# A change to a kernel

A Trainium2 kernel in Tile. Each change is traced through the code before it is run; then its result is given, and at the end why.

## The inputs

From the reference program:

~~~python
kernel_name = 'mk_gnn_preln_d1_gnn_r8_98e71b'
_drawn_inputs = setup_inputs
def setup_inputs(seed: int=0):
    np.random.seed(seed)
    _w = jnp.asarray
    def _rec_inputs():
        import jax
        import jax.numpy as jnp
        _gk = jax.random.key(seed)
        x = -0.0005121 + 1.001 * jax.random.normal(jax.random.fold_in(_gk, 1), (12500, 64), jnp.float32)
        _s = jax.random.randint(jax.random.fold_in(_gk, 2), (100000,), 0, 12500, jnp.int32)
        _d = jax.random.randint(jax.random.fold_in(_gk, 3), (100000,), 0, 12500, jnp.int32)
        _loop = jnp.arange(12500, dtype=jnp.int32)
        src = jnp.concatenate([_s, _d, _loop])
        dst = jnp.concatenate([_d, _s, _loop])
        _o = jnp.argsort(dst, stable=True)
        src = src[_o]
        dst = dst[_o]
        edge_weight1 = jax.random.uniform(jax.random.fold_in(_gk, 12), (212500, 1), jnp.float32, 0.0, 0.999999)
        return (x, src, dst, edge_weight1)
    x, src, dst, edge_weight1 = _rec_inputs()
    def _L0_gnn_setup():
        import jax, jax.numpy as jnp
        import numpy as np
        N_NODES = 6250
        N_EDGES = 100000
        NODE_NF = 64
        HIDDEN_NF = 128
        def _linear_params(key, fan_in, fan_out):
            kw, kb = jax.random.split(key)
            bound = 1.0 / np.sqrt(fan_in)
            W = jax.random.uniform(kw, (fan_in, fan_out), minval=-bound, maxval=bound, dtype=jnp.float32)
            b = jax.random.uniform(kb, (fan_out,), minval=-bound, maxval=bound, dtype=jnp.float32)
            return (W, b)
        key = jax.random.key(seed)
        ks = jax.random.split(key, 8)
        h = jax.random.normal(ks[0], (N_NODES, NODE_NF), dtype=jnp.float32)
        row = jax.random.randint(ks[1], (N_EDGES,), 0, N_NODES)
        col = jax.random.randint(ks[2], (N_EDGES,), 0, N_NODES)
        dist = jax.random.uniform(ks[3], (N_EDGES, 1), dtype=jnp.float32)
        eW1, eb1 = _linear_params(ks[4], 2 * NODE_NF + 1, HIDDEN_NF)
        eW2, eb2 = _linear_params(ks[5], HIDDEN_NF, HIDDEN_NF)
        nW1, nb1 = _linear_params(ks[6], HIDDEN_NF + NODE_NF, HIDDEN_NF)
        nW2, nb2 = _linear_params(ks[7], HIDDEN_NF, NODE_NF)
        return {'h': h, 'row': row, 'col': col, 'dist': dist, 'eW1': eW1, 'eb1': eb1, 'eW2': eW2, 'eb2': eb2, 'nW1': nW1, 'nb1': nb1, 'nW2': nW2, 'nb2': nb2}
    _L0_gnn_all = _L0_gnn_setup()
    _L0_gnn_in = {k: v for k, v in _L0_gnn_all.items() if k in ('eW1', 'eb1', 'eW2', 'eb2', 'nW1', 'nb1', 'nW2', 'nb2')}
    del _L0_gnn_all
    return {'x': x, 'src': src, 'dst': dst, 'edge_weight1': edge_weight1, 'L0_gnn_eW1': _L0_gnn_in['eW1'], 'L0_gnn_eb1': _L0_gnn_in['eb1'], 'L0_gnn_eW2': _L0_gnn_in['eW2'], 'L0_gnn_eb2': _L0_gnn_in['eb2'], 'L0_gnn_nW1': _L0_gnn_in['nW1'], 'L0_gnn_nb1': _L0_gnn_in['nb1'], 'L0_gnn_nW2': _L0_gnn_in['nW2'], 'L0_gnn_nb2': _L0_gnn_in['nb2']}
def setup_inputs(seed=0):
    import zlib
    import numpy as np
    out = dict(_drawn_inputs(seed))
    spreads = {}
    factors = {'edge_weight1': 43.543, 'L0_gnn_eb1': 2.706, 'L0_gnn_nb1': 4.602}
    for name, (base, spread) in spreads.items():
        noise = np.random.default_rng([zlib.crc32(name.encode()), seed]).standard_normal(out[name].shape)
        drawn = base * np.exp(spread * noise) if base else spread * noise
        out[name] = jnp.asarray(drawn.astype(out[name].dtype))
    for name, factor in factors.items():
        out[name] = (out[name] * factor).astype(out[name].dtype)
    return out
~~~

## The kernel

This version passes the check below. Parts that the changes do not touch are left out, as marked.

~~~python
import itertools
from contextlib import ExitStack
import concourse.bass as bass
import concourse.tile as tile
from concourse import mybir
from concourse._compat import with_exitstack
from concourse.masks import make_identity
F32 = mybir.dt.float32
F32R = mybir.dt.float32r
F16 = mybir.dt.float16
BF16 = mybir.dt.bfloat16
I32 = mybir.dt.int32
AF = mybir.ActivationFunctionType
OP = mybir.AluOpType
AX = mybir.AxisListType
PSUM = bass.MemoryType.PSUM
DRAM = bass.MemoryType.DRAM
P = 128
L = 125
# ... lines 20 to 26 left out
TB = BLK // P
PAIR = 2 * BLK
G = 4
W = 144
EPS = 1e-5
LEVELS = [(1, 18, 0), (1, 32, 0), (2, 57, 32), (2, 79, 96), (2, 100, 96), (2, 121, 128), (1, 133, 64), (1, 144, 64)]
LEVELS += [(1, 158, 32), (1, 168, 64), (1, 178, 96), (1, 188, 96), (1, 199, 64), (1, 208, 96)]
ENDS = [P * sum(n for n, _, _ in LEVELS[: w + 1]) for w in range(len(LEVELS))]
SURE = [end - spare for end, (_, _, spare) in zip(ENDS, LEVELS)]
# ... lines 36 to 48 left out
def tile_gnn(ctx: ExitStack, tc: tile.TileContext, x, src, dst, ew, eW1, eb1, eW2, eb2, nW1, nb1, nW2, nb2, out):
    nc = tc.nc
    N, D = x.shape
    H = eW2.shape[0]
    E = src.shape[0]
    assert D == 64 and H == P and N % L == 0
    NB = N // L
# ... lines 56 to 59 left out
    assert LEVELS[-1][1] == -(-E // BLK) and PAD < BLK and PAD % FEW == 0 and (-PAD) % HALF >= FEW
    const = ctx.enter_context(tc.tile_pool(name="const", bufs=1))
    dram = ctx.enter_context(tc.tile_pool(name="dram", bufs=1, space=DRAM))
    q = dram.tile([(NB * CAP + 1) * P, W], F32, name="q")
    zeros = const.tile([ZP, P * G * W // ZP], F32, name="zeros")
    nc.gpsimd.memset(zeros, 0.0)
    quads = q[: NB * ROWS, :].rearrange("(b s) w -> b (s w)", s=G * ROWS)
    fills = [
        (w, B, r)
        for w, (_, _, spare) in enumerate(LEVELS)
        for r in range(SURE[w], ENDS[w], P)
        for B in range(0, NB // G, ZB)
    ]
    ready_at = {w: FILL0 + FILL_EACH * i + FILL_LATE for i, (w, _, _) in enumerate(fills)}
    filled = {w: [] for w in ready_at}
    def fill(w, B, r):
        part = quads[B : B + ZB, r * G * W : min(r + P, ENDS[w]) * G * W].rearrange("b (r n) -> r b n", r=ZP)
        i = nc.scalar.dma_start(part, zeros[:, None, : part.shape[-1]].to_broadcast(list(part.shape))).ins
        for group in ("rows", "loads"):
            tc.declare_no_dep(i, group=group, reason="rows of ranks that lie before the empty slots")
        tc.add_to_no_dep_group(f"fills{w}", i)
        filled[w].append(i.name)
    def rows16(dma, to, of):
        for part in (slice(0, 112), slice(112, L)):
# ... lines 84 to 88 left out
    fp = feeding.enter_context(tc.tile_pool(name="fp", bufs=3, side="right"))
    fp1 = feeding.enter_context(tc.tile_pool(name="fp1", bufs=1, side="right"))
    lp = listing.enter_context(tc.tile_pool(name="lists", bufs=1, side="right"))
    xss = [fp1.tile([P, CH, D], F32, name=f"xs{i}") for i in range(3)]
    x0 = lp.tile([P, NE, D], F32, name="x0")
    srcR = lp.tile([NP, PAIR], I32, name="srcR")
    NT = -(-NP // HB)
    dstR = lp.tile([P, NT, 2, HALF], I32, name="dstR")
    firstR = lp.tile([P, NT], I32, name="firstR")
# ... lines 98 to 106 left out
    ones = const.tile([1, P], F32, name="ones")
    nc.vector.memset(ones, 1.0)
    warm = const.tile([1, 1], F32, name="warm")
# ... lines 110 to 115 left out
    nc.scalar.dma_start(three[0:2, :], rows_of(eW1[2 * D : 2 * D + 1, :], 2))
# ... lines 117 to 132 left out
    at = HB + NP - 1 - (NT - 1) * HB
# ... lines 134 to 137 left out
    ident = const.tile([P, P], F32, name="ident")
    make_identity(nc, ident)
    identb = const.tile([P, P], BF16, name="identb")
    nc.vector.tensor_copy(identb, ident)
    part_i = const.tile([P, 1], I32, name="part_i")
    nc.gpsimd.iota(part_i, pattern=[[0, 1]], base=0, channel_multiplier=1)
    part = const.tile([P, 1], F32, name="part")
    nc.vector.tensor_copy(part, part_i)
    part1 = const.tile([P, 1], F32, name="part1")
    nc.vector.tensor_scalar(part1, part, 1.0, None, op0=OP.add)
    nodes_i = const.tile([P, L], I32, name="nodes_i")
    nc.gpsimd.iota(nodes_i, pattern=[[1, L]], base=1, channel_multiplier=0)
    nodes1 = const.tile([P, L], F32, name="nodes1")
    nc.vector.tensor_copy(nodes1, nodes_i)
    diff = const.tile([P, P], I32, name="diff")
    nc.gpsimd.iota(diff, pattern=[[1, P]], base=0, channel_multiplier=-1)
    w1 = const.tile([P, 2, H], F32, name="w1")
    w1n = const.tile([P, H], F32, name="w1n")
# ... lines 156 to 161 stand in the diff
    nc.vector.scalar_tensor_tensor(same, plus, -float(HB), part, op0=OP.mult, op1=OP.add)
    row = const.tile([P, 2], F32, name="row")
    nc.vector.tensor_copy(row[:, 0:1], same)
    nc.vector.tensor_scalar(row[:, 1:2], plus, float(STEP), None, op0=OP.mult)
    nc.vector.tensor_scalar(plus, same, float(WL + 2), None, op0=OP.is_equal)
    nc.vector.scalar_tensor_tensor(same, plus, -1e6, same, op0=OP.mult, op1=OP.add)
    extras = [const.tile([P, 2, HALF], F32, name=f"extra{i}") for i in range(2)]
    for extra in extras:
        nc.vector.tensor_copy(extra, plus[:, :, None].to_broadcast([P, 2, HALF]))
    before = const.tile([P, P], BF16, name="before")
    nc.vector.tensor_scalar(before, diff, 0.5, float(G), op0=OP.is_gt, op1=OP.mult)
    since = const.tile([P, P], BF16, name="since")
    nc.vector.tensor_scalar(since, diff, 0.5, float(G), op0=OP.is_lt, op1=OP.mult)
    earlier = const.tile([P, TB, TB], BF16, name="earlier")
# ... lines 176 to 178 left out
    none = const.tile([P, NB], BF16, name="none")
    nc.vector.memset(none, 0.0)
    bad = const.tile([P, 2], F32, name="bad")
    nc.vector.memset(bad, 0.0)
    ta = dram.tile([P * NB, 2 * H], F32, name="ta")
    tb = dram.tile([P * NB, 2 * H], F32, name="tb")
    ews = dram.tile([2, NP, 2, 2, HALF], F32, name="ews")
    rowsD = const.tile([P, NT, 2, HALF], BF16, name="rowsD")
    tb0 = dram.tile([P * NE, 2 * H], F32, name="tb0")
    tb00 = dram.tile([P * G, 2 * H], F32, name="tb00")
    ta_buckets, tb_buckets = (t.rearrange("(l b) f -> l b f", b=NB) for t in (ta, tb))
    def product(s, hr, ps, tag, to):
        abs_ = []
        for a in range(2):
            half = slice(a * D, (a + 1) * D)
            ab = ps.tile([P, G // 2, H], F32, name="ab", tag=tag)
            for i in range(G // 2):
                nc.tensor.matmul(ab[:, i], hr[half, i, :], w1[half, s, :], start=True, stop=True)
            abs_.append(ab)
        to = to.rearrange("l (i a) k h -> l a k i h", a=2)
        for a in range(2):
            nc.scalar.copy(halves(to[:, a, 0]), abs_[a])
# ... lines 201 to 207 stand in the diff
    NW = 3
    wins = [const.tile([P, 2, 2, 2, H], F32, name=f"win{i}") for i in range(NW)]
    sels = [const.tile([P, P], BF16, name=f"sel{i}") for i in range(NW)]
    for win in wins:
        nc.vector.memset(win, 0.0)
    def last_rows_of(win):
        for a in range(2):
            at = a * HB + WL
            for g in range(2):
                nc.gpsimd.dma_start(win[at : at + 3, g, a], three2)
    for xs in xss:
        nc.gpsimd.memset(xs, 0.0)
    w2 = const.tile([P, H], F32, name="w2")
    w1g = const.tile([P, H], F32, name="w1g")
    w2n = const.tile([P, D], F32, name="w2n")
    nb1c = const.tile([P, 1], F32, name="nb1c")
    nb2b = const.tile([P, D], F32, name="nb2b")
    b2f = const.tile([P, G, H], F32, name="b2f")
    eb2r = b2f[0:1, 0, :]
    def later_weights():
        nc.gpsimd.dma_start(b2f[0:1], bass.AP(tensor=eb2.tensor, offset=eb2.offset, ap=[[0, 1], [0, G], [1, H]]))
        nc.gpsimd.dma_start(w2, eW2)
        nc.gpsimd.dma_start(w1g, nW1[D:, :])
        nc.gpsimd.dma_start(w2n, nW2)
        nc.gpsimd.dma_start(nb1c, bass.AP(tensor=nb1.tensor, offset=nb1.offset, ap=[[1, P], [1, 1]]))
        nc.gpsimd.dma_start(nb2b, rows_of(nb2, P))
        for a in range(2):
            nc.gpsimd.dma_start(w1n[a * D : (a + 1) * D, :], nW1[:D, :])
    out_rows = out.rearrange("(l b) d -> l b d", b=NB)
    def nodes_in(B, sb):
        b = B * G
# ... lines 239 to 265 stand in the diff
    ld = ctx.enter_context(tc.tile_pool(name="ld", bufs=3))
    wk = ctx.enter_context(tc.tile_pool(name="wk", bufs=2))
    cnt = ctx.enter_context(tc.tile_pool(name="cnt", bufs=1))
    qsp = ctx.enter_context(tc.tile_pool(name="qs", bufs=8))
    top = ctx.enter_context(tc.tile_pool(name="to", bufs=6))
    with ExitStack() as work:
        mm = work.enter_context(tc.tile_pool(name="mm", bufs=4, space=PSUM))
        p2p = work.enter_context(tc.tile_pool(name="p2", bufs=2, space=PSUM))
        sgp = work.enter_context(tc.tile_pool(name="sg", bufs=1, space=PSUM))
        work.enter_context(
            tc.manual_schedule(
# ... lines 277 to 285 stand in the diff
        nc.vector.tensor_scalar(zone, nodes1[:, :NB], -(0.5 + G / 2), 1.0 / G, op0=OP.add, op1=OP.mult)
        nc.vector.tensor_scalar(zone, zone, float(3 * 2**22), None, op0=OP.add)
        nc.vector.tensor_scalar(zone, zone, -float(3 * 2**22), None, op0=OP.add)
        nc.vector.scalar_tensor_tensor(zone, zone, float(ROWS * G - G), numbers, op0=OP.mult, op1=OP.add)
        nc.vector.tensor_copy(upto, zone)
        blk, lists, ranked, summed = {}, {}, {}, {}
        nblocks = -(-E // BLK)
        needed = [min(w for w, (_, end, _) in enumerate(LEVELS) if s < end) for s in range(nblocks)]
        def load_rows(s):
            if s < nblocks:
                p, g = s // 2, s % 2
                if s == 0:
# ... lines 298 to 306 left out
        def spread(s):
            if s < nblocks:
                p, g = s // 2, s % 2
                bc = mm.tile([P, HALF], F32, name="bc", tag="mm")
                nc.tensor.matmul(bc, sels[p % NW], rowsD[:, p // HB, g], start=True, stop=True)
                lists[s] = bc
        def load(s):
            if s < nblocks:
# ... lines 315 to 320 left out
                if g == 0:
                    of = identb[:, p % HB :: HB][:, :, None].to_broadcast([P, 2, HB])
                    nc.scalar.copy(sels[p % NW].rearrange("p (a m) -> p a m", a=2), of)
# ... lines 324 to 331 left out
        def count(s):
            if s >= nblocks:
                return
            for _ in before_count.pop(s, ()):
# ... lines 336 to 338 left out
            def picked():
                bc = lists.pop(s)
                nc.vector.scalar_tensor_tensor(halves(pick), bc, same, extras[p % 2][:, g], op0=OP.is_equal, op1=OP.add)
# ... lines 342 to 345 left out
            if n < BLK:
                nc.vector.memset(oh, 0.0)
                shape.append([n % P, 1, n // P])
            for k, m, at in shape:
                if k * m:
                    nc.vector.tensor_tensor(
                        oh[:k, at : at + m],
                        numbers[:k, None, :].to_broadcast([k, m, NB]),
                        mine[:k, at : at + m, None].to_broadcast([k, m, NB]),
                        op=OP.is_equal,
                    )
            each = wk.tile([P, NB], BF16, name="each")
            with nc.allow_low_precision("whole numbers up to eight"):
                nc.vector.tensor_reduce(each, oh.rearrange("p t b -> p b t"), AX.X, OP.add)
            spread(s)
            yield
            if s:
                counted(s - 1)
            nc.tensor.matmul(upto, before, each, start=False, stop=True, skip_group_check=True)
# ... lines 365 to 369 left out
            wide = [P, TB, TB]
            nc.vector.tensor_tensor(
                alike, mine[:, :, None].to_broadcast(wide), mine[:, None, :].to_broadcast(wide), op=OP.is_equal
            )
            nc.vector.tensor_tensor(terms[:, :, NB:], alike, earlier, op=OP.mult)
            yield
            nc.vector.tensor_tensor(terms[:, :, :NB], oh, upto[:, None, :].to_broadcast([P, TB, NB]), op=OP.mult)
            rank = wk.tile([P, TB], F32, name="rank")
            nc.vector.tensor_reduce(rank, terms, AX.X, OP.add)
            to = top.tile([P, TB], I32, name="to")
# ... lines 380 to 383 left out
            yield
        def counted(s):
            nc.tensor.matmul(upto, since, summed.pop(s), start=False, stop=True, skip_group_check=True)
            limits = [(SURE[w] + 0.1, OP.is_gt) for w in ready_at if s + 1 == ready_at[w]]
            closed = s + 1 == nblocks or needed[s + 1] != needed[s]
            if closed:
                limits.append((SURE[needed[s]] - 0.1, OP.is_lt))
            if s + 1 == nblocks:
                limits.append((ROWS + 0.1, OP.is_gt))
            for limit, op in limits:
                u = wk.tile([1, NB + 1], F32, name="u")
                nc.vector.tensor_tensor(u[:, :NB], upto[:1], zone[:1], op=OP.subtract)
                nc.vector.tensor_scalar(u[:, :NB], u[:, :NB], float(G * limit), None, op0=op)
                nc.vector.tensor_reduce(u[:, NB:], u[:, :NB], AX.X, OP.max)
# ... lines 398 to 403 stand in the diff
            n = min(BLK, E - s * BLK)
            nt = -(-n // P)
            two = [2 if G + t < nt else 1 for t in range(min(G, nt))]
            to = ranked.pop(s)
            places = locE[:, g * TB : (g + 1) * TB, p].rearrange("p (a i t) -> p i t a", a=2, i=2)
            for i in range(2):
                mine = [(t, k) for t, k in enumerate(two) if t // 2 == i]
                qp = mm.tile([P, 2, 2, H], F32, name="qp", tag="mm")
                for t, k in mine:
                    for v in range(2):
                        nc.tensor.matmul(
                            qp[:, t % 2, :k],
# ... lines 416 to 421 left out
                same = [(slice(0, 2), 2)] if mine == [(2 * i, 2), (2 * i + 1, 2)] else [
                    (slice(t % 2, t % 2 + 1), k) for t, k in mine
                ]
                for ts, k in same:
                    nc.scalar.copy(qs[:, ts, :k, :H], qp[:, ts, :k, :])
                for ts, k in same:
                    at = places[:, i, ts, :k]
                    nc.scalar.copy(qs[:, ts, :k, H:], at[:, :, :, None].to_broadcast(list(at.shape) + [W - H]))
                for a in range(2):
                    for t in range(2 * i, 2 * i + 2):
# ... lines 432 to 441 left out
                        tc.declare_no_dep(ins, group="rows", reason="each edge has a row of its own")
                        tc.declare_no_dep(ins, group="loads", reason="loaded ranks were full before")
                        for w in filled:
                            if s < ready_at[w]:
                                tc.declare_no_dep(ins, group=f"fills{w}", reason="ranks before the empty slots")
                            for zeroed in filled[w] if s >= ready_at[w] else []:
                                tc.add_manual_dep(ins, zeroed, AFTER)
                        tc.add_to_no_dep_group("rows", ins)
                        tc.add_to_no_dep_group(f"rows{needed[s]}", ins)
                        last_rows[s] = ins
                yield
        last_rows = {}
        def send_all(s0, s1):
            for s in range(s0, s1):
                load(s + 2)
                i, rest = divmod(s - FILL0, FILL_EACH)
                if rest == 0 and 0 <= i < len(fills):
                    fill(*fills[i])
# ... lines 460 to 465 stand in the diff
                    pending[needed[s]] -= 1
                    yield
        batches = [(w, B, n) for w, (n, _, _) in enumerate(LEVELS) for B in range(NB // G)]
# ... lines 469 to 475 stand in the diff
                return
            c, B, n = batches[i]
            assert not any(pending[: c + 1])
            at = B * G * ROWS + G * (ENDS[c] - n * P)
            qt = ld2.tile([P, G * most, W], F32, name="qt")
            ins = nc.sync.dma_start(
                qt[:, : G * n, :].rearrange("p j w -> p (j w)"),
                q[at : at + G * n * P, :].rearrange("(p j) w -> p (j w)", p=P),
            ).ins
            for later in range(c + 1, len(LEVELS)):
                tc.declare_no_dep(ins, group=f"rows{later}", reason="these ranks were full before")
            tc.add_manual_dep(ins, last_rows[LEVELS[c][1] - 1].name, AFTER)
            tc.add_to_no_dep_group("loads", ins)
            batch[c, B] = [qt, None, None]
            if c == len(LEVELS) - 1:
                node_in[B] = nodes_in(B, ndp[0])
        def fetch_a(i):
            if i >= len(batches):
                return
            c, B, n = batches[i]
            while B not in done_a:
                next(feed)
            a = lda.tile([P, G, 2 * H], F32, name="a")
            nc.sync.dma_start(a, ta_buckets[:, B * G : B * G + G])
            batch[c, B][1] = a
        def of(k):
            c, B, n, g = steps[k]
            return batch[c, B], [((g * G + t) % n * G + (g * G + t) // n, (g * G + t) // n) for t in range(G)]
        def s_turn(k):
            tops = st[k]["one"].rearrange("p g l -> p (g l)").bitcast(BF16)
            lr = mm.tile([L, G, P], F32, name="lr", tag="mm")
            for t in range(G):
                nc.tensor.matmul(lr[:, t, :], tops[:, 2 * t * L + 1 : 2 * (t + 1) * L : 2], identb, start=True, stop=True)
            st[k]["lr"] = lr
        def s_one_t(k):
            oneT = wk.tile([L, G, P], F32, name="oneT")
            nc.scalar.copy(halves(oneT), st[k].pop("lr"))
            st[k]["oneT"] = oneT
        def s_pt(k):
            (qt, a, _), tiles = of(k)
            oneT = st[k].pop("oneT")
            pt = mm.tile([P, G, P], F32, name="pt", tag="mm")
            for t, (j, _) in enumerate(tiles):
                nc.tensor.matmul(
                    pt[:, t, :], qt[:, j, :H], ident, is_transpose=True, start=t == 0, stop=False, skip_group_check=True
                )
            for b, same in itertools.groupby(range(G), lambda t: tiles[t][1]):
                same = list(same)
                cols = slice(same[0], same[-1] + 1)
                for i in range(2):
                    nc.tensor.matmul(
                        pt[:, cols, :],
                        halves(a[:L, b, i * H : (i + 1) * H]),
                        halves(oneT[:, cols, :]),
                        start=False,
                        stop=i == 1,
                        skip_group_check=True,
                    )
            e1 = wk.tile([P, G, P], F32, name="e1")
            nc.scalar.activation(e1, pt, AF.Silu)
# ... lines 536 to 542 stand in the diff
            c, B, n, g = steps[k]
            wide = [P, G // n, n, L]
            loc = qt[:, : G * n, H : H + 1].rearrange("p (j b) w -> p b j w", b=G)
# ... lines 546 to 552 stand in the diff
            st[k] = {"one": one}
        def s_bias(k):
            p2 = p2p.tile([P, G, H], F32, name="p2")
            nc.scalar.copy(p2, b2f)
            st[k]["p2"] = p2
        def s_p2(k):
            e1, p2 = st[k].pop("e1"), st[k].pop("p2")
            for t in range(G):
                nc.tensor.matmul(
                    p2[:, t, :], e1[:, t, :], w2, start=False, stop=t == G - 1, skip_group_check=True
                )
            e2 = wk.tile([P, G, H], F32, name="e2")
            nc.scalar.activation(e2, p2, AF.Silu)
            st[k]["e2"] = e2
        def s_seg(k):
            c, B, n, g = steps[k]
            item, tiles = of(k)
            if g == 0:
                item[2] = sgp.tile([P, G, L], F32, name="seg")
            e2, one = st[k].pop("e2"), st[k].pop("one")
            for t, (j, b) in enumerate(tiles):
                nc.tensor.matmul(item[2][:, b, :], e2[:, t, :], one[:, t, :], start=j < G, stop=j >= G * (n - 1))
        def s_add(k):
            c, B, n, g = steps[k]
            if g < n - 1:
                return
            v = aggT[:, B * G : B * G + G, :]
            seg = batch.pop((c, B))[2]
            if c == 0:
                nc.vector.tensor_copy(v, seg)
# ... lines 583 to 589 stand in the diff
        ]
        hooks = sum(1 for s in turn if s is None)
        def norm(xs, n):
            xs = xs[:, :n, :]
            wide = [P, n, D]
            mean = fp.tile([P, NE], F32, name="mean")[:, :n]
            nc.vector.tensor_reduce(mean, xs, AX.X, OP.add)
            nc.vector.tensor_scalar(mean, mean, 1.0 / D, None, op0=OP.mult)
            cen = fp1.tile([P, NE, D], F32, name="cen")[:, :n]
            nc.vector.tensor_tensor(cen, xs, mean[:, :, None].to_broadcast(wide), op=OP.subtract)
            nc.scalar.activation(xs, cen, AF.Square)
            yield
            var = fp.tile([P, NE], F32, name="var")[:, :n]
            nc.vector.tensor_reduce(var, xs, AX.X, OP.add)
            nc.vector.tensor_scalar(var, var, 1.0 / D, EPS, op0=OP.mult, op1=OP.add)
            nc.scalar.activation(var, var, AF.Sqrt)
            yield
            nc.vector.reciprocal(var, var)
            nc.vector.scalar_tensor_tensor(xs, cen, 0.0, var[:, :, None].to_broadcast(wide), op0=OP.max, op1=OP.mult)
            yield
        def turned(xs, g):
            ht = mm.tile([P, G // 2, P], F32, name="ht", tag="mm")
            for i in range(G // 2):
                nc.tensor.transpose(
                    ht[:, i, :], xs[:, g + 2 * i : g + 2 * i + 2, :].rearrange("p j d -> p (j d)"), ident
                )
            hr = fp.tile([P, G // 2, P], F32, name="hr")
            nc.scalar.copy(hr, ht)
            return hr
        def first_rows(g):
            hr = turned(x0, g)
            yield
            got = fp.tile([P, G, 2, H], F32, name="got", tag="rows")
            yield from product(1, hr, mm, "mm", got)
            yield
# ... lines 625 to 628 left out
            yield
        def loaded(b0, n, xs):
            for part_ in (slice(0, 112), slice(112, L)):
                nc.sync.dma_start(xs[part_, :n, :], x_rows[part_, b0 : b0 + n, :])
            yield
        def normed(b0, n, xs):
            yield from norm(xs, n)
            yield
            ready.add(b0)
        def products(b0, g, xs):
            assert b0 in ready
            b = b0 + g
            hr = turned(xs, g)
# ... lines 642 to 649 stand in the diff
            yield from product(1, hr, mm, "mm", got)
            yield
            nc.sync.dma_start(tb_buckets[:, b : b + G, :], got.rearrange("p g k h -> p g (k h)"))
            done_b.append(b // G)
            yield
        def turns(todo, width):
            todo, doing = [x if type(x) is tuple else (None, x) for x in todo], []
            while todo or doing:
                if todo and len(doing) < width and (todo[0][0] is None or todo[0][0] in ready):
                    doing.append(todo.pop(0)[1])
                for d in list(doing):
                    if next(d, 0) == 0:
                        doing.remove(d)
                    else:
                        yield
        def destinations():
            lim = lp.tile([P, NT], F32, name="lim")
            more = lp.tile([P, 1], F32, name="more")
# ... lines 668 to 671 left out
            nc.vector.tensor_scalar(
                more, row[:, 0:1], FIRST_PAIRS - 0.5, float((NE - G) * P), op0=OP.is_gt, op1=OP.mult
            )
            nc.vector.scalar_tensor_tensor(lim[:, 0:1], lim[:, 0:1], float(G * P - SPAN), more, op0=OP.add, op1=OP.add)
            yield
            nc.scalar.copy(f[:, 0], dstR[:, 0])
            yield
# ... lines 679 to 681 left out
            lot = mm.tile([1, NT, P], F32, name="lot", tag="mm")
            for T in range(NT):
                nc.tensor.transpose(lot[:, T, :], base[:, T : T + 1], ident)
            nc.vector.tensor_scalar(lo[:, :, 0], base, row[:, 1:2], None, op0=OP.add)
            nc.vector.tensor_scalar(lo[:, :, 1], lo[:, :, 0], float(2 * STEP), None, op0=OP.add)
            yield
            nc.scalar.copy(base_i.rearrange("p (t r) -> p t r", r=HB), lot[:, :, :HB])
            for T in range(NT):
                if T:
                    nc.scalar.copy(f[:, T], dstR[:, T])
                nc.vector.tensor_tensor(
                    rowsD[:, T], f[:, T], lo[:, T, :, None].to_broadcast([P, 2, HALF]), op=OP.subtract
                )
                yield
        def sources(h):
            of = slice(h * BLK, (h + 1) * BLK)
            nc.scalar.copy(sf[:, of], srcR[:, of])
            yield
            nc.vector.tensor_scalar(t[:, of], sf[:, of], 0.5 - NB / 2, 1.0 / NB, op0=OP.add, op1=OP.mult)
            nc.vector.tensor_scalar(t[:, of], t[:, of], float(3 * 2**22), None, op0=OP.add)
            nc.vector.tensor_scalar(t[:, of], t[:, of], -float(3 * 2**22), None, op0=OP.add)
            yield
            nc.vector.scalar_tensor_tensor(sf[:, of], t[:, of], -float(NB), sf[:, of], op0=OP.mult, op1=OP.add)
            yield
            for v, to in ((sf, bkt), (t, locE)):
                for k0 in range(h * TB, (h + 1) * TB, 4):
                    tr = mm.tile([P, 4, NP], F32, name="tr", tag="mm")
                    for k in range(4):
                        nc.tensor.transpose(tr[:, k, :], v[:, (k0 + k) * P : (k0 + k + 1) * P], ident[:NP, :NP])
                    nc.scalar.add(to[:, k0 : k0 + 4, :], tr, 1.0 if to is locE else 0.0)
                    yield
        def edge_weights():
            nc.scalar.copy(halves(ewH), ewR)
# ... lines 715 to 717 left out
            yield
        def checks():
            ends = lp.tile([P, 2, 2 * NT], F32, name="ends")
            fv, low = f.rearrange("p t g e -> p (t g) e"), lo.rearrange("p t g -> p (t g)")
            for i, (op, sign, limit) in enumerate(((OP.max, 1.0, WL - 0.5), (OP.min, -1.0, 0.5))):
                for j in range(2 * NT):
                    nc.vector.tensor_reduce(ends[:, i, j : j + 1], fv[:, j : j + 1, :], AX.X, op)
                    yield
                nc.vector.tensor_tensor(ends[:, i, :], ends[:, i, :], low, op=OP.subtract)
                nc.vector.tensor_scalar(ends[:, i, :], ends[:, i, :], sign, limit, op0=OP.mult, op1=OP.is_gt)
                yield
            nc.vector.tensor_reduce(bad[:, 0:1], ends.rearrange("p i g -> p (i g)"), AX.X, OP.max)
            yield
        def groups():
# ... lines 732 to 735 left out
            for i, b0 in enumerate(starts):
                if i + 2 < len(starts):
                    todo.append((b0, loaded(*of[i + 2])))
# ... lines 739 to 743 left out
        with listing:
# ... lines 745 to 766 left out
            for _ in range(2):
                p2 = p2p.tile([P, G, H], F32, name="p2")
                nc.tensor.matmul(p2, ones, b2f[0:1], start=True, stop=True)
                nc.scalar.copy(b2f, p2)
            for _ in count0:
                pass
            for _ in range(2):
                list(todo.pop(0))
# ... lines 775 to 777 left out
            for i, _ in enumerate(send_all(0, 2 * FIRST)):
                for _ in range(2 if i < PIECES else 4):
                    next(feed, None)
        aggp = ctx.enter_context(tc.tile_pool(name="aggp", bufs=1))
        aggT = aggp.tile([P, NB, L], F32, name="aggT")
        ld2 = work.enter_context(tc.tile_pool(name="ld2", bufs=NQ))
        lda = work.enter_context(tc.tile_pool(name="lda", bufs=NA))
        ones_ = work.enter_context(tc.tile_pool(name="ones", bufs=NO))
        ndp = []
        pieces = send_all(2 * FIRST, nblocks)
        LEAD = 3 * PIECES
        total = PIECES * (nblocks - 2 * FIRST)
        goal_of = lambda w: min(PIECES * (LEVELS[w][1] - 2 * FIRST) + LEAD, total)
        for done in range(1, goal_of(0) + 1):
            next(pieces)
            for _ in range(3):
# ... lines 794 to 805 stand in the diff
        now = PLAN_FETCH
# ... lines 807 to 814 stand in the diff
                    while len(marks) > 1 and at >= marks[1][0]:
                        marks.pop(0)
                    (t0, n0), (t1, n1) = (marks * 2)[:2]
                    goal = n0 + (n1 - n0) * (at + 1 - t0) / max(t1 - t0, 1)
                    if ndp:
                        goal = n1 if at + 1 == t1 else n0
                    while done < total and (done + 1 <= goal + 0.001 or ndp and sent - now < PLAN_AHEAD):
                        next(pieces, None)
                        done += 1
                        now = max(now + PLAN_PIECE, sent - PLAN_ROOM)
                        sent = max(sent, now) + PLAN_SENT
                        sent_by[done] = sent
                    at += 1
                    for _ in range(2):
                        if not ndp and next(feed, 0) == 0:
                            feeding.close()
                            for name, bufs in (("nd_in", NQ + 2), ("nd", 2)):
                                ndp.append(work.enter_context(tc.tile_pool(name=name, bufs=bufs, side="right")))
                    if tails and next(tails[0], 0) == 0:
                        tails.pop(0)
                else:
                    f, ahead = s
                    if 0 <= k + ahead < len(steps):
                        f(k + ahead)
# ... lines 839 to 853 stand in the diff
        with tc.tile_pool(name="fin", bufs=2) as fin, tc.tile_pool(name="fps", bufs=4, space=PSUM) as fps:
            for B in range(NB // G):
                for _ in nodes(B, *nodes_in(B, fin), fps, fin, "fps"):
                    pass
def general_sums(tc, N, E, NB, H, src, dst, ew, ta, tb, aggT, w1d_row, eb1, w2, ident, ones, eb2r, part):
    nc = tc.nc
    NR = -(-(N + P) // P)
    ET = E // P
    with ExitStack() as ctx:
        gd = ctx.enter_context(tc.tile_pool(name="gd", bufs=1, space=DRAM))
        gc = ctx.enter_context(tc.tile_pool(name="gc", bufs=1))
        gw = ctx.enter_context(tc.tile_pool(name="gw", bufs=1))
        gp = ctx.enter_context(tc.tile_pool(name="gp", bufs=1, space=PSUM))
        sums = gd.tile([NR * P, H], F32, name="sums")
# ... lines 868 to 873 left out
        nc.sync.dma_start(
            sums.rearrange("(p r) d -> p r d", r=NR), zero[:, None, :].to_broadcast([P, NR, H])
        )
        diff = gc.tile([P, P], I32, name="diff")
        nc.gpsimd.iota(diff, pattern=[[1, P]], base=0, channel_multiplier=-1)
        before = gc.tile([P, P], F32, name="before")
        nc.vector.tensor_scalar(before, diff, 0.0, None, op0=OP.is_lt)
        spare = gc.tile([P, 1], F32, name="spare")
        nc.vector.tensor_scalar(spare, part, float(N), None, op0=OP.add)
        def tile_of(at, n):
            col = lambda v: v[bass.ds(at, n)].rearrange("(p o) -> p o", o=1)
            si = gw.tile([P, 1], I32, name="si")
            nc.sync.dma_start(si[:n], col(src))
            di = gw.tile([P, 1], I32, name="di")
# ... lines 888 to 892 left out
            nc.vector.tensor_tensor(pre[:n], pre[:n], eb1b[:n], op=OP.add)
            for k, (idx, table) in enumerate(((si, ta[:]), (di, tb[:]))):
# ... lines 895 to 901 left out
                nc.vector.tensor_tensor(got[:n, :H], got[:n, :H], got[:n, H:], op=OP.add)
                nc.vector.tensor_tensor(pre[:n], pre[:n], got[:n, :H], op=OP.add)
# ... lines 904 to 906 left out
            nc.tensor.transpose(srow[:n, :n], sf[:n].to_broadcast([n, n]), ident[:n, :n])
            same = gw.tile([P, P], F32, name="same")
            nc.vector.tensor_tensor(same[:n, :n], srow[:n, :n], sf[:n].to_broadcast([n, n]), op=OP.is_equal)
            scr = gw.tile([P, P], F32, name="scr")
            nc.vector.tensor_tensor(scr[:n, :n], same[:n, :n], before[:n, :n], op=OP.mult)
            off = gw.tile([P, 1], F32, name="off")
            nc.vector.tensor_reduce(off[:n], scr[:n, :n], AX.X, OP.max)
# ... lines 914 to 916 left out
            ti = gw.tile([P, 1], I32, name="gti")
            nc.vector.tensor_tensor(ti[:n], to[:n], sf[:n], op=OP.add)
            pt = gp.tile([P, P], F32, name="gpt")
            nc.tensor.transpose(pt[:, :n], pre[:n], ident[:n, :n])
            e1 = gw.tile([P, P], F32, name="ge1")
            nc.scalar.activation(e1[:, :n], pt[:, :n], AF.Silu)
# ... lines 923 to 926 left out
            nc.scalar.activation(e2[:n], p2[:n], AF.Silu)
            ps = gp.tile([P, H], F32, name="gps")
            nc.tensor.matmul(ps[:n], same[:n, :n], e2[:n], start=True, stop=True)
            add = gw.tile([P, H], F32, name="gadd")
            nc.scalar.copy(add[:n], ps[:n])
            nc.gpsimd.indirect_dma_start(
                out=sums[:],
                out_offset=bass.IndirectOffsetOnAxis(ap=ti[:n, :], axis=0),
                in_=add[:n],
                in_offset=None,
                compute_op=OP.add,
# ... lines 938 to 942 left out
        for b in range(NB):
            sb = gw.tile([L, H], F32, name="sb")
            nc.sync.dma_start(sb, sums[: NB * L, :].rearrange("(l b) d -> l b d", b=NB)[:, b, :])
            tp = gp.tile([P, L], F32, name="tp")
            nc.tensor.transpose(tp, sb, ident[:L, :L])
            nc.scalar.copy(aggT[:, b, :], tp)
# ... lines 949 to 953 left out
def kernel(**inputs):
# ... lines 955 to 961 left out
    for name in _INS:
        a = _np.ascontiguousarray(inputs[name])
        arrays[f"in_{name}_dram"] = a
        args.append(nc.dram_tensor(f"in_{name}_dram", a.shape, _mybir.dt.from_np(a.dtype), kind="ExternalInput").ap())
    for i, (shape, dtype) in enumerate(_OUTS):
        dt = _mybir.dt.from_np(_np.dtype(dtype))
        args.append(nc.dram_tensor(f"out_{i}_dram", shape, dt, kind="ExternalOutput").ap())
# ... lines 969 to 972 left out
~~~

## The check

Each version is built for the chip and then run in the instruction-level simulator with its race detector on. The run must end, and the outputs must be finite and agree with the reference within bounds. A version can fail by a data race, a semaphore race, a deadlock, NaN or inf, wrong values, a read of memory that it has not written, or a refusal by the build. The simulator fills memory that was never written with NaN and refuses most reads of bytes that still belong to an earlier tile. Tile gives a tile its slot at its first write; tiles of one tag take their slots in the order in which the code first writes them, while other ready work may be reordered; a deadlock over slots is found when the kernel is built.

## Change 1, to the kernel above

~~~diff
--- before.py
+++ after.py
@@ -156,6 +156,7 @@
     for a in range(2):
         half = slice(a * D, (a + 1) * D)
         nc.gpsimd.dma_start(w1[half, :, :], eW1[: 2 * D, :].rearrange("(s k) f -> k s f", s=2))
+    flag_i = const.tile([1, 1], I32, name="flag_i")
     same = const.tile([P, 1], F32, name="same")
     plus = const.tile([P, 1], F32, name="plus")
     nc.vector.tensor_scalar(plus, part, HB - 0.5, None, op0=OP.is_gt)
@@ -201,7 +202,7 @@
         yield
         for a in range(2):
             nc.vector.tensor_tensor(to[:, a, 1], abs_[a], to[:, a, 0], op=OP.subtract)
-    hd = dram.tile([P, NB // 2, P], F32, name="hd")
+    own = dram.tile([P, NB // G, G * L], F32, name="own")
     bkt = const.tile([P, 2 * TB, NP], BF16, name="bkt")
     locE = const.tile([P, 2 * TB, NP], BF16, name="locE")
     base_i = const.tile([1, NT * HB], I32, name="base_i")
@@ -239,27 +240,31 @@
         xr = sb.tile([L, G, D], F32, name="xr")
         rows16(nc.sync.dma_start, xr, x_rows[:, b : b + G, :])
         nc.gpsimd.tensor_tensor(xr, xr, nb2b[:L, None, :].to_broadcast([L, G, D]), op=OP.add)
-        hr = sb.tile([P, G // 2, P], F32, name="hrn")
-        nc.sync.dma_start(hr, hd[:, b // 2 : b // 2 + G // 2, :])
-        return xr, hr
-    def nodes(B, xr, hr, ps, sb, tag):
+        zo = sb.tile([P, G * L], F32, name="zo")
+        nc.sync.dma_start(zo, own[:, B, :])
+        return xr, zo
+    def nodes(B, xr, zo, ps, sb, tag, bank=None, then=()):
         b = B * G
-        zs = sb.tile([P, 2, G // 2, L], F32, name="zs")
-        z = [ps.tile([P, G // 2, L], F32, name="z", tag=tag) for _ in range(2)]
-        for a in range(2):
-            nc.tensor.matmul(z[a], w1g, aggT[:, b + a : b + G : 2, :], start=True, stop=False)
-        for a in range(2):
-            half = slice(a * D, (a + 1) * D)
-            nc.tensor.matmul(z[a], w1n[half, :], hr[half, :, :L], start=False, stop=True)
-        for a in range(2):
-            nc.scalar.activation(zs[:, a], z[a], AF.Silu, bias=nb1c)
+        sums = aggT[:, b : b + G, :].rearrange("p t l -> p (t l)")
+        zs = sb.tile([P, G, L], F32, name="zs")
+        zsv = zs.rearrange("p t l -> p (t l)")
+        if bank is not None:
+            nc.tensor.matmul(bank, w1g, sums, start=False, stop=True, skip_group_check=True)
+            nc.scalar.activation(zsv, bank, AF.Silu, bias=nb1c)
+        else:
+            z = ps.tile([P, G * L], F32, name="z", tag=tag)
+            nc.tensor.matmul(z, w1g, sums, start=True, stop=True)
+            nc.vector.tensor_tensor(zo, z, zo, op=OP.add)
+            nc.scalar.activation(zsv, zo, AF.Silu, bias=nb1c)
         yield
         o = ps.tile([L, G, D], F32, name="o", tag=tag)
         for t in range(G):
-            nc.tensor.matmul(o[:, t, :], zs[:, t % 2, t // 2, :], w2n, start=True, stop=True)
+            nc.tensor.matmul(o[:, t, :], zs[:, t, :], w2n, start=True, stop=True)
         yield
         os_ = sb.tile([L, G, D], F32, name="os")
         nc.vector.tensor_tensor(os_, o, xr, op=OP.add)
+        for more in then:
+            nc.vector.tensor_copy(bank, more())
         yield
         rows16(nc.sync.dma_start, out_rows[:, b : b + G, :], os_)
     NQ, NA, NO = 4, 3, 5
@@ -277,9 +282,10 @@
                 engines={mybir.EngineType.PE, mybir.EngineType.DVE, mybir.EngineType.Activation, mybir.EngineType.SP}
             )
         )
-        misc = sgp.tile([P, 2 * NB + L], F32, name="misc")
-        upto, numbers, spots = misc[:, :NB], misc[:, NB : 2 * NB], misc[:, 2 * NB :]
-        nc.tensor.matmul(upto, before, none, start=True, stop=True)
+        misc = sgp.tile([P, G * P], F32, name="misc")
+        upto, numbers, spots = misc[:, :NB], misc[:, NB : 2 * NB], misc[:, 2 * NB : 2 * NB + L]
+        bank = misc[:, : G * L]
+        nc.tensor.matmul(misc, before, none[:, 0:1].to_broadcast([P, G * P]), start=True, stop=True)
         nc.vector.tensor_scalar(numbers, nodes1[:, :NB], -1.0, None, op0=OP.add)
         nc.vector.tensor_copy(spots, nodes1)
         zone = const.tile([P, NB], F32, name="zone")
@@ -398,6 +404,14 @@
                 nc.vector.tensor_tensor(bad[:1, 1:2], bad[:1, 1:2], u[:, NB:], op=OP.add)
             if closed and LEVELS[needed[s]][2]:
                 nc.vector.scalar_tensor_tensor(upto, zone, float(G * ENDS[needed[s]]), upto, op0=OP.add, op1=OP.max)
+        def flagged():
+            s = wk.tile([P, 1], F32, name="s")
+            nc.vector.tensor_tensor(s, bad[:, 0:1], bad[:, 1:2], op=OP.add)
+            turned_ = mm.tile([1, P], F32, name="turned", tag="mm")
+            nc.tensor.transpose(turned_, s, ident)
+            m = wk.tile([1, 1], F32, name="m")
+            nc.vector.tensor_reduce(m, turned_, AX.X, OP.max)
+            nc.vector.tensor_copy(flag_i, m)
         def send(s):
             p, g = s // 2, s % 2
             win, pick = blk.pop(s)
@@ -460,6 +474,7 @@
                 for j, _ in enumerate(itertools.zip_longest(send(s), count(s + 1))):
                     if s + 1 == nblocks and j == 1:
                         counted(s)
+                        flagged()
                     pending[needed[s]] -= j == PIECES - 1
                     yield
                 if s + 1 == nblocks:
@@ -469,7 +484,8 @@
         steps = [(w, B, n, g) for w, B, n in batches for g in range(n)]
         PIECES = 1 + TB // G
         pending = [needed.count(w) for w in range(len(LEVELS))]
-        batch, st = {}, {}
+        batch, st, fetched = {}, {}, []
+        final = (len(LEVELS) - 1) * (NB // G)
         most = max(n for _, _, n in batches)
         def fetch(i):
             if i >= len(batches):
@@ -536,7 +552,10 @@
             st[k]["e1"] = e1
             c, B, n, g = steps[k]
             if g == n - 1:
-                fetch(c * (NB // G) + B + NQ)
+                i = c * (NB // G) + B
+                while len(fetched) <= i + NQ and (len(fetched) < final or i + 3 >= final):
+                    fetched.append(0)
+                    fetch(len(fetched) - 1)
                 fetch_a(c * (NB // G) + B + NA)
         def s_one(k):
             (qt, _, _), tiles = of(k)
@@ -546,7 +565,7 @@
             one = ones_.tile([P, G, L], F32, name="one")
             nc.vector.tensor_tensor(
                 one.rearrange("p (b j) l -> p b j l", j=n),
-                spots[:, None, None, :].to_broadcast(wide),
+                (spots if c < len(LEVELS) - 1 else nodes1)[:, None, None, :].to_broadcast(wide),
                 loc[:, tiles[0][1] : tiles[0][1] + G // n].to_broadcast(wide),
                 op=OP.is_equal,
             )
@@ -583,7 +602,10 @@
             else:
                 nc.vector.tensor_tensor(v, v, seg, op=OP.add)
             if c == len(LEVELS) - 1:
-                tails.append(nodes(B, *node_in.pop(B), mm, ndp[1], "mm"))
+                if B == 0:
+                    nc.vector.tensor_copy(bank, node_in[0][1])
+                then = [lambda: node_in[B + 1][1]] if B + 1 < NB // G else []
+                tails.append(nodes(B, *node_in[B], mm, ndp[1], "mm", bank, then))
         tails, node_in = [], {}
         turn = [
             (s_pt, 1), (s_add, -2), None, (s_bias, 1), (s_p2, 0), (s_one, 3), None, (s_turn, 2), (s_one_t, 2), None, (s_seg, -1), None,
@@ -642,8 +664,14 @@
             yield
             rows_a = fp.tile([P, G, 2, H], F32, name="rows_a", tag="rows")
             yield from product(0, hr, mm, "mm", rows_a)
-            nc.sync.dma_start(hd[:, b // 2 : (b + G) // 2, :], hr)
-            yield
+            zos = fp1.tile([P, G * L], F32, name=f"zos{b // G % 2}")
+            zo = mm.tile([P, G // 2, 2, L], F32, name="zo", tag="mm")
+            for a in range(2):
+                half = slice(a * D, (a + 1) * D)
+                nc.tensor.matmul(zo[:, :, a], w1n[half, :], hr[half, :, :L], start=True, stop=True)
+            nc.scalar.copy(zos, zo.rearrange("p i a l -> p (i a l)"))
+            yield
+            nc.sync.dma_start(own[:, b // G, :], zos)
             nc.sync.dma_start(ta_buckets[:, b : b + G, :], rows_a.rearrange("p g k h -> p g (k h)"))
             done_a.append(b // G)
             got = fp.tile([P, G, 2, H], F32, name="got", tag="rows")
@@ -794,12 +822,13 @@
                 next(feed, None)
         for i in range(NQ):
             fetch(i)
+            fetched.append(i)
             if i < NA:
                 fetch_a(i)
         first = -3
         marks = [(0, goal_of(0))]
         for w in range(1, len(LEVELS)):
-            start = w * (NB // G) - NQ
+            start = w * (NB // G) - (NQ if w < len(LEVELS) - 1 else 3)
             by = sum(x[2] for x in batches[: start + 1]) - 2
             marks.append((hooks * (by - first), goal_of(w)))
         opens = [PIECES * (end - 2 * FIRST) for _, end, _ in LEVELS]
@@ -807,8 +836,9 @@
         sent_by = {n + 1: PLAN_SENT * (n + 1 - opens[0]) for n in range(done)}
         sent = sent_by[done]
         at = 0
-        for k in range(first, len(steps) + 2):
-            for s in turn:
+        ending = [(s_add, -2), (s_seg, -1), None, None, (s_add, -1), None, None]
+        for k in range(first, len(steps) + 1):
+            for s in turn if k < len(steps) else ending:
                 if s is None:
                     w, _, n, g = steps[min(max(k, 0), len(steps) - 1)]
                     now = max(now, sent_by[opens[w]] + PLAN_FETCH) + PLAN_STEP[n] / hooks
@@ -839,15 +869,6 @@
         for t in tails:
             for _ in t:
                 pass
-    flag_i = const.tile([1, 1], I32, name="flag_i")
-    with tc.tile_pool(name="fl", bufs=1) as fl, tc.tile_pool(name="flp", bufs=1, space=PSUM) as flp:
-        fp = flp.tile([1, P], F32, name="fp")
-        s = fl.tile([P, 1], F32, name="s")
-        nc.vector.tensor_tensor(s, bad[:, 0:1], bad[:, 1:2], op=OP.add)
-        nc.tensor.transpose(fp, s, ident)
-        m = fl.tile([1, 1], F32, name="m")
-        nc.vector.tensor_reduce(m, fp, AX.X, OP.max)
-        nc.vector.tensor_copy(flag_i, m)
     flag = nc.values_load(flag_i[0:1, 0:1], min_val=0, max_val=1000)
     with tc.If(flag > 0):
         general_sums(tc, N, E, NB, H, src, dst, ew, ta, tb, aggT, eW1[2 * D : 2 * D + 1, :], eb1, w2, ident, ones, eb2r, part)
~~~

### Trace

1. The hunks, in order.
- `flag_i` moves up in `const`.
- DRAM `hd` becomes `own` [128, 25, 500], with NB = 12500/125 = 100 and G = 4.
- `nodes_in` loads `zo` from `own`; `nodes` gets a `bank` path (PSUM, `start=False`) and a plain path.
- `misc` grows to [128, 512] fp32; `bank = misc[:, :500]` overlaps `upto`, `numbers`, `spots`; the opening matmul covers all of `misc`.
- `flagged()` is new, with a tile `turned` of tag "mm".
- `flagged()` is called after the last `counted`.
- `fetched` is new, and `final` = 13·25 = 325.
- `s_pt` fetches in a while loop.
- `s_one` reads `nodes1` on the last level.
- `s_add` seeds `bank`.
- `products` adds a PSUM tile `zo` [128, 2, 2, 125] of tag "mm", two matmuls, a copy to `zos0/1`, and a DMA to `own`.
- `marks` and `ending` change.
- The closing flag block goes.

2. Seeding `misc`. 512 fp32 is 2 KiB, one bank. The matmul has `start=True`, 128 output partitions and 512 columns. It writes zeros and sets the bit on every column and quadrant. Its moving operand is a step-0 bf16 broadcast in SBUF, paired with bf16 `before`; the Trainium skill does not say whether a zero step is accepted on that operand, so this stays a small build risk. Every later matmul into `misc` has `start=False`. The Trainium skill, PSUM — Partial Sum Buffer, states that VectorE writes leave the bits alone. So `tensor_copy(bank, zo)` followed by `matmul(bank, w1g, sums, start=False)` adds onto the seed as intended.

3. Is `bank` overwritten while columns 0 to 324 are still in use? The first seed is at step (13, 0). `fetch` of level 13 asserts `not any(pending[:14])`, so every `count` and `counted` is traced before it. `s_one` runs 3 steps ahead and `s_add` 2 behind, so the last level-12 `s_one` precedes the seed. Level 13 reads `nodes1`, which holds the same values as `spots`. All are accesses to one tile, and Tile orders them.

4. The fetch loop. `fetched` starts at length 4. At i = 0 it fetches 4. At i = 100 it fetches 104. At i = 320 it fetches 324. At i = 321 the length is 325 and 324 >= 325 is false, so nothing is fetched. At i = 322 it fetches 325 and 326. At i = 349 it calls `fetch(353)`, which returns at once. In one turn `s_pt(k+1)` fetches batch k+5 before `s_one(k+3)` is traced. Batch 325 is read by `s_one` in turn 322 and was fetched in turn 321. Each batch is fetched once and in time.

5. The order of seeds. `s_add` appends one tail per turn, a tail needs four `next` calls, and `turn` has four hooks. In turn k, tail B runs: matmul and Silu on `bank` at hook 1, `o` at hook 2, the copy of `node_in[B+1][1]` at hook 3, and the output DMA at hook 4. Each `s_add` call binds its own `B` for the lambda, and `node_in[B+1]` was filled several turns earlier. In `ending`, the second-last tail gets two hooks, then the last is appended behind it. `tails[0]` is served first, so the copy for the last B precedes its matmul. `s_seg` of the last step comes before `(s_add, -1)`. The data flow holds.

6. Slots of `nd_in`, `bufs` 6. At steady state turn k loads B = k+5 while tail k−2 is still to run, which would make eight `xr` tiles wanted. The two SP loads beyond six then wait for releases traced later. Before the change `fetch(i + NQ)` had the same lead of five, and `xr` lived just as long, so the count is inherited. The unit of lead depends on lines 460 to 475 and the `marks`, partly left out. `zo` for B+1 is released one tail earlier than `hr` was. The change adds no pressure here.

7. `flagged()`. `bad[:, 0:1]` is written by `checks`, and `bad[:1, 1:2]` last by the final `counted`, just before. Where `checks` is driven is left out. `turned` takes one "mm" slot and `tensor_reduce` frees it straight away. `flag_i` is written before `values_load`. The removed block takes only the pools `fl` and `flp` with it.

8. The new matmuls in `products`:
`nc.tensor.matmul(zo[:, :, a], w1n[half, :], hr[half, :, :L], start=True, stop=True)`.
For a = 0 both operands lie on partitions 0 to 63; for a = 1 on partitions 64 to 127. The Trainium skill, TensorE: Matmul & The Clock Gate, says the row position follows the operands' start partition and that matmuls in distinct row groups run concurrently. These two are therefore different row tiles. `zo` is 500 fp32, 2000 bytes, one bank. a = 0 writes columns 0–124 and 250–374, and a = 1 writes 125–249 and 375–499, both on all four quadrants.

9. Does anything order the two? They are neighbours on TensorE, with no other engine's instruction between them. Tile gives two TensorE instructions queue order only, which is not enough across row tiles in one bank. The PSUM page reports that two TensorE writes from different row tiles of one tiling mode into one bank × quadrant raise `PSUM_COLLISION`, and says to guard PSUM by bank × quadrant, not by address. The code before the change kept such pairs apart: `product` allocates one `ab` per `a` inside the loop, and the old `nodes` had `z[0]` and `z[1]`. The new `zo` is allocated once, outside the loop. No semaphore or manual dependency is added. The conflict arises in the first `products` call and in each of the 25.

10. Apart from the conflict, the values are right. The second `start=True` clears bits only. Layout (i, a) gives node t = 2i + a, which matches `sums` and `zs[:, t]`. `scalar.copy` reads all 500 written columns. `w1n` is now read earlier; the call of `later_weights` is left out. `own[:, B]` is written during the feed, before `ndp` opens. SBUF grows by 4000 bytes for `zos` and about 6 KiB in `nd_in`; the total cannot be formed.

11. Weighing. The seeding, fetch and tail order close on the printed lines. A build refusal over space or the broadcast operand is possible but not shown. The two row-tile matmuls into the single bank of `zo` are unordered on every schedule and are met early, so the forecast is a PSUM bank conflict.

Verdict before the run: it fails with a data race (chance of passing: 12 in 100).

### Result

The version failed with a data race.

~~~text
PsumBankConflict: PSUM bank conflict (core 0): PE WRITE(zo_678) and the earlier PE WRITE(zo_678) both use PSUM bank 0, partitions 0-31, and nothing orders them: the earlier instruction is PE instruction #107 and engine PE is only synchronized with PE instructions through #100. PSUM collision: two Tensor Engine matmuls from different row tiles (stationary operands at SBUF partitions 0 and 64, tiling mode 64x128) write the same PSUM bank quadrant (partitions 0-127 and 0-127) without ordering. The PE array runs different row tiles of one tiling mode concurrently; on trn2 this is NRT error 1004 (PSUM_COLLISION) at 4 or more fp32 columns per matmul and silently wrong sums at 1-2 columns.
Prior Instruction I-679 :  PE Matmult wait:S[Activation_49]>=46 out=[dt.float32@zo_678_set:[[500, 128], [250, 2], [1, 125]]] in=[dt.float32@hr_619_set:[[256, 64], [128, 2], [1, 125]], dt.float32@w1n_141_set:[[128, 64], [1, 128]]] start_tensor_calc=True stop_tensor_calc=True tile_size=(64, 128) tile_position=(0, 0)  update:S[PE_49]++1
Current Instruction I-680 :  PE Matmult wait:S[DMASW1_49]>=32 out=[dt.float32@zo_678_set+125:[[500, 128], [250, 2], [1, 125]]] in=[dt.float32@hr_619_set+16384:[[256, 64], [128, 2], [1, 125]], dt.float32@w1n_141_set+8192:[[128, 64], [1, 128]]] start_tensor_calc=True stop_tensor_calc=True tile_size=(64, 128) tile_position=(64, 0)  update:S[PE_49]++1
~~~

## Trying a fix

Steps 8 and 9 found it. In the message, PE instruction #107 is the `a = 0` matmul, I-679 at `tile_position=(0, 0)`; I-680 at (64, 0) writes the same `zo_678`, bank 0. Each row half needs its own PSUM tile, as `product` gives `ab`.

~~~diff
--- before.py
+++ after.py
@@ -666,9 +666,10 @@
             yield from product(0, hr, mm, "mm", rows_a)
             zos = fp1.tile([P, G * L], F32, name=f"zos{b // G % 2}")
-            zo = mm.tile([P, G // 2, 2, L], F32, name="zo", tag="mm")
+            zosv = zos.rearrange("p (i a l) -> p i a l", i=G // 2, a=2)
             for a in range(2):
                 half = slice(a * D, (a + 1) * D)
-                nc.tensor.matmul(zo[:, :, a], w1n[half, :], hr[half, :, :L], start=True, stop=True)
-            nc.scalar.copy(zos, zo.rearrange("p i a l -> p (i a l)"))
+                zo = mm.tile([P, G // 2, L], F32, name="zo", tag="mm")
+                nc.tensor.matmul(zo, w1n[half, :], hr[half, :, :L], start=True, stop=True)
+                nc.scalar.copy(zosv[:, :, a], zo)
             yield
             nc.sync.dma_start(own[:, b // G, :], zos)
~~~

Two live `zo` tiles lie in different banks, and a reused bank waits for the ScalarE copy out of it. The strided copies fill all 500 columns of `zos` in the same node order. Each copy directly follows its matmul, so a second slot of the four in "mm" cannot deadlock against the first. SBUF is unchanged. What remains is a later fault hidden so far, in the `nd_in` slots or in the sharing of `bank`. Chance of passing: 82 in 100.

The patched version passed the check.

The run confirms that one PSUM tile per row half removes the conflict, and that the "mm" slots, the `nd_in` slots and the sharing of `bank` pass the check; the patched version was not run on a chip. The patch cures the fault. It gives up only the single copy into `zos`, now two strided ones, and keeps the whole change. The two matmuls stay free to overlap when two slots are free.

## Why change 1 failed

The deciding rule is in the Trainium skill, PSUM — Partial Sum Buffer: different row tiles of one tiling mode run concurrently and may not write one bank × quadrant unordered. Each matmul writes 250 columns, above the 4 at which error 1004 is reported, so a chip would meet the fault too (not run).

The trace in hindsight. The forecast was right. Steps 8 and 9 decided it. Step 4 takes batch numbers for turn numbers: "read by `s_one` in turn 322 and was fetched in turn 321". Four levels have n = 2, so batch 325 is step 425, fetched in turn 421 and read in turn 422; the order holds. Step 6 is wrong that lines 460 to 475 and the `marks` are partly left out: they are printed, in the kernel or in the diff, and only constants such as `FIRST` and the `PLAN_` ones are missing. Those pace `pieces`; the lead of the fetches follows from `s_pt` and `fetched`. Step 7 (`checks`) and step 10 (`later_weights`) rested on left-out lines. The patched version differs only in `zo` and its copies, so the build accepts the space, the `nd_in` slots and the step-0 operand; the step-0 operand and the seeded `bank` are not run on a chip. The trace named no second fault, and the run showed none.

To carry over. When a change adds or merges matmuls whose operands start at different partitions, such as 0 and 64, check that no two different row tiles of one tiling mode write one bank × quadrant without a wait or an explicit drain between them. A PSUM tile for each row tile is the simple way. Disjoint columns of one bank and queue order on TensorE do not keep different row tiles of one tiling mode apart.
